# A change to a kernel

A Trainium2 kernel in raw Bass. Each change is traced through the code before it is run; then its result is given, and at the end why.

## The inputs

From the reference program:

~~~python
kernel_name = 'mk_adaln_ffn_d1_seqx_r2_5ca7ce'
_drawn_inputs = setup_inputs
def setup_inputs(seed: int=0):
    np.random.seed(seed)
    _w = jnp.asarray
    def _rec_inputs():
        import jax
        import jax.numpy as jnp
        _rk = jax.random.key(seed)
        x = -7.109e-05 + 0.9999 * jax.random.normal(jax.random.fold_in(_rk, 1), (32, 128, 2048), jnp.float32)
        _lenS = 128 - jax.random.randint(jax.random.fold_in(_rk, 7), (32,), 0, max(1, 128 // 4) + 1, jnp.int32)
        _lenS2 = 128 - jax.random.randint(jax.random.fold_in(_rk, 8), (32,), 0, max(1, 128 // 4) + 1, jnp.int32)
        itok_B_0_30 = jax.random.randint(jax.random.fold_in(_rk, 11), (32,), 0, 31, jnp.int32)
        return (x, itok_B_0_30)
    x, itok_B_0_30 = _rec_inputs()
    def _L0_cond_setup():
        import jax, jax.numpy as jnp
        import numpy as np
        B, C, D, T, S = (64, 128, 128, 2048, 32)
        key = jax.random.key(seed)
        k1, k2, k3 = jax.random.split(key, 3)
        x = jax.random.normal(k1, (B, C, T), dtype=jnp.float32)
        subjects = jax.random.randint(k2, (B,), 0, S, dtype=jnp.int64)
        weights = jax.random.normal(k3, (S, C, D), dtype=jnp.float32) * (1.0 / np.sqrt(C))
        return {'x': x, 'subjects': subjects, 'weights': weights}
    _L0_cond_all = _L0_cond_setup()
    _L0_cond_in = {k: v for k, v in _L0_cond_all.items() if k in ('weights',)}
    del _L0_cond_all
    def _L0_ffn_setup():
        import jax, jax.numpy as jnp
        import numpy as np
        BATCH, TOK, DIM, OUT = (4, 1024, 2048, 2048)
        E, R, TOP_K = (8, 16, 2)
        SCALING = 16.0 / R
        key = jax.random.key(seed)
        ks = jax.random.split(key, 6)
        return {'x': jax.random.normal(ks[0], (BATCH, TOK, DIM), dtype=jnp.float32), 'W_base': jax.random.normal(ks[1], (OUT, DIM), dtype=jnp.float32) / np.sqrt(DIM), 'b_base': jax.random.normal(ks[2], (OUT,), dtype=jnp.float32) * 0.01, 'W_gate': jax.random.normal(ks[3], (E, DIM), dtype=jnp.float32) * 0.01, 'A': jax.random.normal(ks[4], (E, R, DIM), dtype=jnp.float32) / np.sqrt(DIM), 'B': jax.random.normal(ks[5], (OUT, OUT // OUT * R * 0 + R), dtype=jnp.float32)[None].repeat(E, 0) * 0.0 + jax.random.normal(ks[5], (E, OUT, R), dtype=jnp.float32) * 0.02}
    _L0_ffn_all = _L0_ffn_setup()
    _L0_ffn_in = {k: v for k, v in _L0_ffn_all.items() if k in ('W_base', 'b_base', 'W_gate', 'A', 'B')}
    del _L0_ffn_all
    return {'x': x, 'itok_B_0_30': itok_B_0_30, 'L0_cond_weights': _L0_cond_in['weights'], 'L0_ffn_W_base': _L0_ffn_in['W_base'], 'L0_ffn_b_base': _L0_ffn_in['b_base'], 'L0_ffn_W_gate': _L0_ffn_in['W_gate'], 'L0_ffn_A': _L0_ffn_in['A'], 'L0_ffn_B': _L0_ffn_in['B']}
def setup_inputs(seed=0):
    import zlib
    import numpy as np
    out = dict(_drawn_inputs(seed))
    spreads = {}
    factors = {'L0_ffn_b_base': 8.0}
    for name, (base, spread) in spreads.items():
        noise = np.random.default_rng([zlib.crc32(name.encode()), seed]).standard_normal(out[name].shape)
        drawn = base * np.exp(spread * noise) if base else spread * noise
        out[name] = jnp.asarray(drawn.astype(out[name].dtype))
    for name, factor in factors.items():
        out[name] = (out[name] * factor).astype(out[name].dtype)
    return out
~~~

## The kernel

This version passes the check below. Parts that the changes do not touch are left out, as marked.

~~~python
from contextlib import ExitStack
import concourse.bass as bass
from concourse import mybir
P = 128
NB = 32
T = 2048
O = 2048
KC = T // P
OC = 512
NOC = O // OC
E, R = 8, 16
ER = E * R
HW = ER + E
GK = OC // P
NG = KC // GK
NW = O // P
# ... lines 17 to 24 left out
F32 = mybir.dt.float32
BF16 = mybir.dt.bfloat16
F16 = mybir.dt.float16
U32 = mybir.dt.uint32
# ... lines 29 to 40 stand in the diff
    return b * NG + (SPLIT_W + NG * NW - NG)
def adaln_ffn_kernel(nc, x, idx, w_cond, w_base, b_base, w_gate, a_lora, b_lora, out):
    with ExitStack() as ctx:
        def sb(name, shape, dt=F32):
            return ctx.enter_context(nc.sbuf_tensor(name, shape, dt))
        def bank(name):
            return ctx.enter_context(nc.psum_tensor(name, [P, OC], F32))
        def sem(name):
            return ctx.enter_context(nc.semaphore(name))
        WT = sb("WT", [P, 2, KC, O], F16)
        AT = sb("AT", [P, 2, KC, HW], F16)
        BT = sb("BT", [P, 2, O], F16)
        inv_w = sb("inv_w", [P, O], BF16)
        inv_ag = sb("inv_ag", [P, HW])
        inv_b = sb("inv_b", [P, ER])
        bias = sb("bias", [P, O])
        X = [sb("x_even", [P, T]), sb("x_odd", [P, T])]
        XP = sb("x_parts", [P, 2, T], F16)
        Y = sb("y_parts", [P, 2, KC, P], F16)
        WC = sb("w_cond", [P, P])
        WCP = sb("w_cond_parts", [P, 2, P], F16)
        spare = sb("spare", [P, T])
        scaled_acc = sb("scaled_acc", [P, OC])
        h = sb("h", [P, HW])
        hw = sb("hw", [P, E, R])
        hwT = sb("hwT", [P, 2, P], F16)
        diag = sb("diag", [P, 2, 2, P])
        ident = sb("ident", [P, P])
        ones = sb("ones", [P, P])
# ... lines 70 to 86 stand in the diff
        exps = sb("exps", [P, E])
        exp_sum = sb("exp_sum", [P, 1])
        found = sb("found", [P, E])
        first = sb("first", [P, 1])
        pick1 = sb("pick1", [P, E])
# ... lines 92 to 103 left out
        hw_scale = sb("hw_scale", [P, 1])
        hw_inv = sb("hw_inv", [P, 1])
        acc = [bank("acc0"), bank("acc1")]
        delta = [bank("delta0"), bank("delta1")]
# ... lines 108 to 124 stand in the diff
        pool_chain = sem("pool_chain")
        amax_ready = sem("amax_ready")
        amax_shared = sem("amax_shared")
        xw_scale_ready = sem("xw_scale_ready")
# ... lines 129 to 136 stand in the diff
        small_filled = sem("small_filled")
        small_hi = sem("small_hi")
        small_emptied = sem("small_emptied")
        b_reordered = sem("b_reordered")
        bt_copied = sem("bt_copied")
        bt_hi = sem("bt_hi")
        bt_parts = sem("bt_parts")
        h_ready = sem("h_ready")
        shifted_ready = sem("shifted_ready")
        exps_ready = sem("exps_ready")
        hw_ready = sem("hw_ready")
        hwT_filled = sem("hwT_filled")
        hwT_hi = sem("hwT_hi")
        hwT_ready = sem("hwT_ready")
        acc_done = sem("acc_done")
        acc_read = sem("acc_read")
        finished = sem("finished")
        dve_chain = sem("dve_chain")
        rows_w = w_base.rearrange("(n p) t -> n p t", p=P)
        a_rows = a_lora.rearrange("e r t -> (e r) t")
        b_rows = b_lora.rearrange("e (p j) r -> p e (j r)", p=P)
# ... lines 158 to 164 stand in the diff
        @block.sync
        def _(sp):
            def load_xw(b, par):
                load_x(b, par)
                load_w(b)
            def load_x(b, par):
                sp.dma_start(X[par][:, :], x[bass.ds(b, 1)].rearrange("a p t -> p (a t)")).then_inc(x_in[par], 16)
            def load_w(b):
                row = sp.value_load(idx_sb[0:1, bass.ds(b, 1)], min_val=0, max_val=w_cond.shape[0] - 1)
                if not (isinstance(b, int) and b == 0):
                    sp.wait_ge(xw_parts, b)
                sp.dma_start(WC[:, :], w_cond[bass.ds(row, 1)].rearrange("a c d -> c (a d)")).then_inc(w_in, 16)
            def store(b, par):
                for oc in range(NOC):
                    sp.wait_ge(finished, b * NOC + (oc + 1))
                    sp.dma_start(out[bass.ds(b, 1), :, oc * OC:(oc + 1) * OC].rearrange("a p t -> p (a t)"),
# ... lines 181 to 201 stand in the diff
                    sp.dma_start(stage[s], rows_w[bass.ds(q * 4 + s, 1)].rearrange("a p t -> p (a t)")
# ... lines 203 to 211 stand in the diff
            with sp.Fori(0, (NB - 4) // 2) as i:
                for b, par, n in ((i * 2 + 1, 1, i), (i * 2 + 2, 0, i + 1)):
                    store(b, par)
                    sp.wait_ge(out_done[par], (n + 1) * (16 * NOC))
                    load_xw(b + 2, par)
            store(NB - 3, 1)
            sp.wait_ge(out_done[1], 16 * NOC * (NB // 2 - 1))
# ... lines 219 to 221 left out
            for par in range(2):
                sp.wait_ge(out_done[par], 16 * NOC * NB // 2)
        @block.gpsimd
        def _(pool):
            nc.gpsimd.memset(ident[:, :], 0.0).then_inc(pool_chain, 1)
            pool.wait_ge(pool_chain, 1)
            nc.gpsimd.affine_select(out=ident[:, :], in_=ident[:, :], compare_op=ALU.not_equal, fill=1.0, base=0,
                                    pattern=[[-1, P]], channel_multiplier=1).then_inc(consts, 1)
# ... lines 230 to 249 stand in the diff
                    pool.wait_ge(xw_parts, b + 1)
                    add_bias(par)
        @block.scalar
        def _(act):
            def split_x_hi(b, par):
                act.wait_ge(xw_scale_ready, b + 1)
                nc.scalar.activation(XP[:, 0, :], X[par][:, :], ACT.Copy, scale=xw_scale[:, 0:1])
                nc.scalar.activation(WCP[:, 0, :], WC[:, :], ACT.Copy, scale=xw_scale[:, 1:2]).then_inc(xw_hi, 1)
            def split_y_hi(group, banks, j):
                act.wait_ge(tr_filled, group + j + 1)
# ... lines 260 to 270 stand in the diff
            def split_w_hi(r, group):
                for j in range(NG):
                    act.wait_ge(tr_filled, group + j + 1)
                    nc.scalar.activation(WT[:, 0, GK * j:GK * (j + 1), bass.ds(r * P, P)],
                                         chunks(ring, j), ACT.Copy).then_inc(tr_hi, 1)
            def exp_row(b):
                act.wait_ge(shifted_ready, b + 1)
# ... lines 278 to 332 stand in the diff
                exp_row(b)
                split_hwT_hi(b)
                split_x_hi(b + 1, 1 - par)
                for j in range(NG):
                    split_y_hi(group_y(b + 1), tr, j)
# ... lines 338 to 343 left out
        def _(dve):
            chain = {"base": 0, "n": 0}
            def link(ins):
                chain["n"] += 1
                ins.then_inc(dve_chain, 1)
                dve.wait_ge(dve_chain, chain["base"] + chain["n"])
            def power_of_two(dst, src, clamped):
                link(nc.vector.tensor_scalar(clamped, src, TINY, None, ALU.max))
                link(nc.vector.tensor_scalar(dst.bitcast(U32), clamped.bitcast(U32), EXP_MASK, None, ALU.bitwise_and))
            def find_x_maxima(b, par, n):
                dve.wait_ge(x_in[par], 16 * (n + 1))
                nc.vector.tensor_reduce(amax[:, 0:1], X[par][:, :], AX_X, ALU.max, apply_absolute_value=True)
                dve.wait_ge(w_in, 16 * (b + 1))
                nc.vector.tensor_reduce(amax[:, 1:2], WC[:, :], AX_X, ALU.max,
                                        apply_absolute_value=True).then_inc(amax_ready, 1)
            def scale_x(b, par):
                dve.wait_ge(amax_shared, b + 1)
                power_of_two(pow2[:, :], amax_all[:, :], clamped[:, :])
                link(nc.vector.reciprocal(rpow2[:, :], pow2[:, :]))
                nc.vector.tensor_scalar(xw_scale[:, :], rpow2[:, :], TOP, None, ALU.mult).then_inc(xw_scale_ready, 1)
                link(nc.vector.scalar_tensor_tensor(out=y_inv[:, par:par + 1], in0=pow2[:, 0:1], scalar=Y_UNIT,
                                                    in1=pow2[:, 1:2], op0=ALU.mult, op1=ALU.mult))
            def split_x_lo(b, par):
                dve.wait_ge(xw_hi, b + 1)
                nc.vector.scalar_tensor_tensor(out=XP[:, 1, :], in0=X[par][:, :], scalar=xw_scale[:, 0:1],
                                               in1=XP[:, 0, :], op0=ALU.mult, op1=ALU.subtract)
                nc.vector.scalar_tensor_tensor(out=WCP[:, 1, :], in0=WC[:, :], scalar=xw_scale[:, 1:2],
                                               in1=WCP[:, 0, :], op0=ALU.mult, op1=ALU.subtract).then_inc(xw_parts, 1)
            def split_lo(hi, dst, dst_hi, src, down=1.0):
                dve.wait_ge(tr_hi, hi + 1)
                nc.vector.scalar_tensor_tensor(out=dst, in0=src, scalar=down, in1=dst_hi,
                                               op0=ALU.mult, op1=ALU.subtract).then_inc(tr_emptied, 1)
            def split_y_lo(hi, banks, j):
                ks = slice(GK * j, GK * (j + 1))
                split_lo(hi + j, Y[:, 1, ks, :], Y[:, 0, ks, :], chunks(banks, j), Y_DOWN)
# ... lines 379 to 387 stand in the diff
                if scale_dst is None:
                    nc.vector.tensor_scalar(diag[0:p, parity, 0, :], ident[0:p, :], row_rpow2[0:p, :], TOP,
                                            ALU.mult, ALU.mult)
                else:
# ... lines 392 to 397 stand in the diff
                                                    in1=inv_ag[:, :], op0=ALU.mult, op1=ALU.mult))
                link(nc.vector.tensor_reduce(neg_max[:, :], h[:, ER:HW], AX_X, ALU.max, negate=True))
                nc.vector.tensor_scalar(shifted[:, :], h[:, ER:HW], neg_max[:, :], None,
                                        ALU.add).then_inc(shifted_ready, 1)
# ... lines 402 to 425 left out
                link(nc.vector.tensor_tensor(hw_flat, hw_flat, inv_b[:, :], ALU.mult))
                link(nc.vector.tensor_reduce(hw_max[:, :], hw_flat, AX_X, ALU.max, apply_absolute_value=True))
                power_of_two(hw_pow2[:, :], hw_max[:, :], hw_clamped[:, :])
                link(nc.vector.reciprocal(hw_rpow2[:, :], hw_pow2[:, :]))
                nc.vector.tensor_scalar(hw_inv[:, :], hw_pow2[:, :], 1.0 / TOP, None, ALU.mult)
# ... lines 431 to 491 stand in the diff
                chain["base"], chain["n"] = q * (4 * per_block) + (start - 8 * per_block), 0
# ... lines 493 to 505 stand in the diff
            def period(b, par, n):
                routing(b, par)
                split_hwT_lo(b)
# ... lines 509 to 515 stand in the diff
                    split_y_lo(split_y(b + 1), tr, j)
                finish(b, par, NOC - 1, (NOC - 1) % 2)
            start, per_row = chain["base"] + chain["n"], 26
            with dve.Fori(0, (NB - 2) // 2) as i:
                for k, (b, par, n) in enumerate(((i * 2 + 1, 1, i + 1), (i * 2 + 2, 0, i + 1))):
                    chain["base"], chain["n"] = i * (2 * per_row) + (start + k * per_row), 0
                    period(b, par, n)
                    assert chain["n"] == per_row, chain["n"]
# ... lines 524 to 530 stand in the diff
        def _(pe):
            def three(dst, lhs, rhs, start, stop):
                nc.tensor.matmul(dst, lhs[0], rhs[0], start=start, stop=False)
                nc.tensor.matmul(dst, lhs[0], rhs[1], start=False, stop=False)
                return nc.tensor.matmul(dst, lhs[1], rhs[0], start=False, stop=stop)
            def cond_group(emptied, banks, j):
                if emptied is not None:
                    pe.wait_ge(tr_emptied, emptied)
                for c in range(GK):
                    ks = slice((GK * j + c) * P, (GK * j + c + 1) * P)
                    mm = three(banks[j % len(banks)][:, c * P:(c + 1) * P], [XP[:, s, ks] for s in range(2)],
                               [WCP[:, s, :] for s in range(2)], True, True)
                mm.then_inc(tr_filled, 1)
            def lora_features(b, splits):
                for j in range(NG):
                    pe.wait_ge(tr_emptied, splits + (j + 1))
                    for k in range(GK * j, GK * (j + 1)):
                        mm = three(h_ps[:, 0:HW], [Y[:, s, k, :] for s in range(2)], [AT[:, s, k, :] for s in range(2)],
                                   k == 0, k == KC - 1)
                mm.then_inc(h_ready, 1)
            def base_step(oc, half, k):
                cols = bass.ds(oc * OC, OC)
                three(acc[half][:, :], [Y[:, s, k, :] for s in range(2)], [WT[:, s, k, cols] for s in range(2)],
                      k == 0, k == KC - 1)
            def delta_step(oc, half):
                cols = bass.ds(oc * OC, OC)
                three(delta[half][:, :], [hwT[:, s, :] for s in range(2)], [BT[:, s, cols] for s in range(2)],
# ... lines 558 to 564 stand in the diff
                if emptied is not None:
# ... lines 566 to 630 stand in the diff
                for oc in range(NOC):
                    pe.wait_ge(acc_read, b * NOC + (oc - 1))
                    for k in range(KC):
                        base_step(oc, oc % 2, k)
                        if oc == 1 and k == GK - 1:
                            pe.wait_ge(hwT_ready, b + 1)
# ... lines 637 to 662 left out
    for i, (shape, dtype) in enumerate(_OUTS):
# ... lines 664 to 669 left out
~~~

## The check

Each version is built for the chip and then run in the instruction-level simulator with its race detector on. The run must end, and the outputs must be finite and agree with the reference within bounds. A version can fail by a data race, a semaphore race, a deadlock, NaN or inf, wrong values, a read of memory that it has not written, or a refusal by the build. The simulator fills memory that was never written with NaN and refuses most reads of bytes that still belong to an earlier tile.

## Change 1, to the kernel above

~~~diff
--- before.py
+++ after.py
@@ -29,12 +29,14 @@
 I32 = mybir.dt.int32
 AX_X = mybir.AxisListType.X
 RMAX = bass.bass_isa.ReduceOp.max
-GROUP_A = NG
-GROUP_B = 2 * NG
+GROUP_W0, GROUP_Y0, GROUP_A, GROUP_B = range(0, 4 * NG, NG)
 GROUP_W = 3 * NG
+SPLIT_W0, SPLIT_Y0, SPLIT_A = range(0, 3 * NG, NG)
 SPLIT_W = 2 * NG
-FILL_A, FILL_G, FILL_GT, FILL_W, FILL_B = range(5)
-ROWS_A, ROWS_G, ROWS_W, ROWS_B = range(4)
+FILL_W0, FILL_A, FILL_G, FILL_GT, FILL_W1, FILL_B = range(6)
+FILL_W = 4
+ROWS_W0, ROWS_A, ROWS_G, ROWS_W1, ROWS_B = range(5)
+ROWS_W = 3
 def group_y(b):
     return b * NG + (GROUP_W + NG * NW - NG)
 def split_y(b):
@@ -70,17 +72,18 @@
         iota_m8 = sb("iota_m8", [P, E])
         idx_sb = sb("idx", [1, NB], I32)
         amax = sb("amax", [P, 2])
-        wait_taker = sb("wait_taker", [P, 2])
+        wait_taker = sb("wait_taker", [P, 5])
         amax_all = sb("amax_all", [P, 2])
         clamped = sb("clamped", [P, 2])
         pow2 = sb("pow2", [P, 2])
         rpow2 = sb("rpow2", [P, 2])
         xw_scale = sb("xw_scale", [P, 2])
         y_inv = sb("y_inv", [P, 2])
-        row_sum = sb("row_sum", [P, 2])
+        row_sum = sb("row_sum", [P, 4])
         row_clamped = sb("row_clamped", [P, 1])
         row_pow2 = sb("row_pow2", [P, 1])
         row_rpow2 = sb("row_rpow2", [P, 1])
+        row_scale = sb("row_scale", [P, 4])
         b_scale = sb("b_scale", [P, 1])
         neg_max = sb("neg_max", [P, 1])
         shifted = sb("shifted", [P, E])
@@ -108,17 +111,21 @@
         tr = [bank("tr0"), bank("tr1")]
         ring = tr + [acc[1], delta[1]]
         h_ps = bank("h_ps")
+        hwT_ps = h_ps[:, 2 * P:3 * P]
         small = bank("small")
         xp_f32 = XP[:, :, :].rearrange("p s t -> p (s t)").bitcast(F32)
-        stage = [X[1][:, :], bias[:, :], spare[:, :], xp_f32]
-        STAGE_A, STAGE_G, STAGE_B = range(3)
-        STAGE_BT = STAGE_B
-        b_by_column = WT[:, 1, KC - 2:KC, :].rearrange("p k o -> p (k o)").bitcast(F32)
-        discard = BT[:, 0, :]
+        stage = [X[1][:, :], xp_f32, bias[:, :], spare[:, :]]
+        STAGE_A, STAGE_B = 2, 3
+        gate_staged = BT[0:E, :, :].rearrange("p s o -> p (s o)").bitcast(F32)
+        b_by_column = WT[:, 1, 0:GK, O // 2:O].bitcast(F32)
+        b_transposed = WT[:, 0, 0:GK, O // 2:O].bitcast(F32)
+        discard_a = WT[:, 0, GK:2 * GK, O - OC:O]
+        discard_b = WT[:, 0, 2 * GK:3 * GK, O - OC:O]
         idx_in = sem("idx_in")
         x_in = [sem("x_even_in"), sem("x_odd_in")]
         w_in = sem("w_in")
         stage_in = [sem(f"stage{i}_in") for i in range(4)]
+        gate_in = sem("gate_in")
         bias_in = sem("bias_in")
         out_done = [sem("out_even_done"), sem("out_odd_done")]
         consts = sem("consts")
@@ -129,8 +136,10 @@
         xw_hi = sem("xw_hi")
         xw_parts = sem("xw_parts")
         bias_added = sem("bias_added")
+        row0_bias_added = sem("row0_bias_added")
         rows_summed = sem("rows_summed")
         rows_scale = sem("rows_scale")
+        block_scaled = sem("block_scaled")
         tr_filled = sem("tr_filled")
         tr_hi = sem("tr_hi")
         tr_emptied = sem("tr_emptied")
@@ -158,7 +167,6 @@
         bias_row = b_base.rearrange("(a o) -> a o", a=1).to_broadcast([P, O])
         NJ = O // P
         b_staged = stage[STAGE_B].rearrange("p (e j r) -> p e j r", e=E, j=NJ)
-        b_columns = b_by_column.rearrange("p (j e r) -> p e j r", e=E, j=NJ)
         def chunks(banks, j):
             return banks[j % len(banks)][:, :].rearrange("p (k n) -> p k n", k=GK)
         block = ctx.enter_context(nc.Block())
@@ -181,21 +189,18 @@
                                  X[par][:, oc * OC:(oc + 1) * OC]).then_inc(out_done[par], 16)
             sp.dma_start(idx_sb[:, :], idx.rearrange("(a b) -> a b", a=1)).then_inc(idx_in, 16)
             load_x(0, 0)
-            sp.dma_start(stage[STAGE_A], a_rows).then_inc(stage_in[STAGE_A], 16)
+            sp.dma_start(stage[0], rows_w[0]).then_inc(stage_in[0], 16)
             sp.wait_ge(idx_in, 16)
             load_w(0)
-            sp.dma_start(stage[STAGE_G][0:E, :], w_gate).then_inc(stage_in[STAGE_G], 16)
+            sp.dma_start(stage[STAGE_A], a_rows).then_inc(stage_in[STAGE_A], 16)
             sp.dma_start(stage[STAGE_B].rearrange("p (e n) -> p e n", e=E), b_rows).then_inc(stage_in[STAGE_B], 16)
-            for r in range(4):
-                if r == 0:
-                    sp.wait_ge(tr_filled, GROUP_A + NG)
-                elif r == 1:
-                    sp.wait_ge(small_filled, FILL_GT + 1)
-                elif r == 2:
-                    sp.wait_ge(bt_parts, 1)
-                else:
-                    sp.wait_ge(tr_filled, NG)
-                sp.dma_start(stage[r], rows_w[r]).then_inc(stage_in[r], 16)
+            sp.dma_start(gate_staged, w_gate).then_inc(gate_in, 16)
+            sp.wait_ge(tr_filled, GROUP_Y0 + NG)
+            sp.dma_start(stage[1], rows_w[1]).then_inc(stage_in[1], 16)
+            sp.wait_ge(tr_filled, GROUP_A + NG)
+            sp.dma_start(stage[2], rows_w[2]).then_inc(stage_in[2], 16)
+            sp.wait_ge(b_reordered, 1)
+            sp.dma_start(stage[3], rows_w[3]).then_inc(stage_in[3], 16)
             with sp.Fori(1, NW // 4) as q:
                 for s in range(4):
                     sp.wait_ge(tr_filled, q * (4 * NG) + (GROUP_W + NG * (s - 3)))
@@ -203,9 +208,9 @@
                                  ).then_inc(stage_in[s], 16)
             sp.wait_ge(tr_filled, GROUP_W + NG * (NW - 3))
             load_xw(1, 1)
-            sp.wait_ge(tr_filled, GROUP_W + NG * (NW - 2))
+            sp.wait_ge(tr_filled, GROUP_W + NG * (NW - 1))
             sp.dma_start(bias[:, :], bias_row).then_inc(bias_in, 16)
-            sp.wait_ge(bias_added, 1)
+            sp.wait_ge(row0_bias_added, 1)
             store(0, 0)
             sp.wait_ge(out_done[0], 16 * NOC)
             load_xw(2, 0)
@@ -230,20 +235,39 @@
             for e in range(E):
                 nc.gpsimd.memset(iota_m8[:, e:e + 1], float(e - E)).then_inc(consts, 1)
             nc.gpsimd.memset(ones[:, :], 1.0).then_inc(consts, 1)
+            def take_wait(col):
+                nc.gpsimd.tensor_tensor(wait_taker[:, col:col + 1], ones[:, 0:1], ones[:, 0:1], ALU.mult)
             def share_maxima(b):
                 pool.wait_ge(amax_ready, b + 1)
-                nc.gpsimd.tensor_tensor(wait_taker[:, :], amax[:, :], ones[:, 0:2], ALU.mult)
+                take_wait(4)
                 nc.gpsimd.partition_all_reduce(amax_all[:, :], amax[:, :], P, RMAX).then_inc(amax_shared, 1)
-            def add_bias(par):
-                nc.gpsimd.tensor_tensor(X[par][:, :], X[par][:, :], bias[:, :], ALU.add).then_inc(bias_added, 1)
+            def add_bias(par, added=bias_added):
+                nc.gpsimd.tensor_tensor(X[par][:, :], X[par][:, :], bias[:, :], ALU.add).then_inc(added, 1)
+            def scale_block(r, s):
+                pool.wait_ge(rows_scale, r + (ROWS_W + 1))
+                take_wait(s)
+                slot = (ROWS_W + s) % 4
+                nc.gpsimd.tensor_scalar(stage[s], stage[s], row_scale[:, slot:slot + 1], None,
+                                        ALU.mult).then_inc(block_scaled, 1)
             pool.wait_ge(consts, E + 2)
             share_maxima(0)
+            pool.wait_ge(stage_in[STAGE_B], 16)
+            for k in range(GK):
+                mm = nc.gpsimd.tensor_copy(
+                    b_by_column[:, k, :].rearrange("p (j e r) -> p e j r", j=NJ // GK, e=E),
+                    b_staged[:, :, k * (NJ // GK):(k + 1) * (NJ // GK), :])
+            mm.then_inc(b_reordered, 1)
+            scale_block(2, 2)
+            scale_block(3, 3)
+            with pool.Fori(1, NW // 4) as q:
+                for s in range(4):
+                    scale_block(q * 4 + s, s)
             share_maxima(1)
             pool.wait_ge(bias_in, 16)
-            pool.wait_ge(finished, NOC)
-            add_bias(0)
             pool.wait_ge(xw_parts, 2)
             add_bias(1)
+            pool.wait_ge(finished, NOC)
+            add_bias(0, row0_bias_added)
             with pool.Fori(0, (NB - 2) // 2) as i:
                 for b, par in ((i * 2 + 2, 0), (i * 2 + 3, 1)):
                     share_maxima(b)
@@ -260,11 +284,11 @@
                 nc.scalar.activation(Y[:, 0, GK * j:GK * (j + 1), :], chunks(banks, j),
                                      ACT.Copy, scale=Y_DOWN).then_inc(tr_hi, 1)
             def sum_rows(n, rows, junk):
-                p = rows.shape[0]
-                nc.scalar.activation(junk, rows, ACT.Abs, accum_out=row_sum[0:p, n % 2:n % 2 + 1]).then_inc(rows_summed, 1)
-            def sum_w_rows(r, s, loads, part):
+                slot = n % 4
+                nc.scalar.activation(junk, rows, ACT.Abs, accum_out=row_sum[:, slot:slot + 1]).then_inc(rows_summed, 1)
+            def sum_w_rows(n, r, s, loads, part):
                 act.wait_ge(stage_in[s], loads)
-                sum_rows(s + 1, stage[s].rearrange("p (k n) -> p k n", k=KC), WT[:, part, :, bass.ds(r * P, P)])
+                sum_rows(n, stage[s].rearrange("p (k n) -> p k n", k=KC), WT[:, part, :, bass.ds(r * P, P)])
             def copy_scales(fill, dst):
                 act.wait_ge(small_filled, fill + 1)
                 nc.scalar.copy(dst, small[:, 0:dst.shape[1]]).then_inc(small_emptied, 1)
@@ -278,55 +302,56 @@
                 nc.scalar.activation(exps[:, :], shifted[:, :], ACT.Exp, accum_out=exp_sum[:, :]).then_inc(exps_ready, 1)
             def split_hwT_hi(b):
                 act.wait_ge(hwT_filled, b + 1)
-                nc.scalar.activation(hwT[:, 0, :], small[:, 0:P], ACT.Copy).then_inc(hwT_hi, 1)
+                nc.scalar.activation(hwT[:, 0, :], hwT_ps, ACT.Copy).then_inc(hwT_hi, 1)
+            sum_w_rows(ROWS_W0, 0, 0, 16, 0)
+            split_x_hi(0, 0)
             act.wait_ge(stage_in[STAGE_A], 16)
-            sum_rows(ROWS_A, stage[STAGE_A], discard)
-            act.wait_ge(stage_in[STAGE_G], 16)
-            sum_rows(ROWS_G, stage[STAGE_G][0:E, :], BT[0:E, 1, :])
-            split_x_hi(0, 0)
-            act.wait_ge(stage_in[STAGE_B], 16)
-            nc.scalar.copy(b_columns, b_staged).then_inc(b_reordered, 1)
-            for j in range(NG):
-                split_y_hi(0, ring, j)
+            sum_rows(ROWS_A, stage[STAGE_A].rearrange("p (k n) -> p k n", k=GK), discard_a)
+            copy_scales(FILL_W0, inv_w[:, 0:P])
+            split_w_hi(0, GROUP_W0)
+            for j in range(NG):
+                split_y_hi(GROUP_Y0, ring, j)
             copy_scales(FILL_A, inv_ag[:, 0:ER])
             for j in range(NG):
                 act.wait_ge(tr_filled, GROUP_A + j + 1)
                 nc.scalar.activation(AT[:, 0, GK * j:GK * (j + 1), 0:ER], chunks(ring, j), ACT.Copy).then_inc(tr_hi, 1)
             copy_scales(FILL_G, inv_ag[:, ER:HW])
+            sum_w_rows(ROWS_W1, 1, 1, 16, 0)
             act.wait_ge(small_filled, FILL_GT + 1)
             nc.scalar.activation(AT[:, 0, :, ER:HW], small[:, 0:KC * E].rearrange("p (k e) -> p k e", k=KC),
                                  ACT.Copy).then_inc(small_hi, 1)
-            sum_w_rows(0, 0, 32, 0)
-            bt_cols = stage[STAGE_BT].rearrange("q (p j) -> q j p", j=NJ)
+            bt_cols = b_transposed.rearrange("q k (p j) -> q j k p", j=NJ)
             for j in range(NG):
                 act.wait_ge(tr_filled, GROUP_B + j + 1)
-                nc.scalar.copy(bt_cols[:, GK * j:GK * (j + 1), :], chunks(ring, j)).then_inc(bt_copied, 1)
+                nc.scalar.copy(bt_cols[:, GK * j:GK * (j + 1), :, :],
+                               chunks(ring, j).rearrange("q c (k p) -> q c k p", k=GK)).then_inc(bt_copied, 1)
             act.wait_ge(bt_copied, NG)
-            act.wait_ge(rows_summed, ROWS_W + 1)
-            sum_rows(ROWS_B, stage[STAGE_BT], discard)
-            copy_scales(FILL_W, inv_w[:, 0:P])
-            split_w_hi(0, GROUP_W)
-            sum_w_rows(1, 1, 32, 0)
-            act.wait_ge(rows_scale, ROWS_B + 1)
-            nc.scalar.activation(BT[:, 0, :], stage[STAGE_BT], ACT.Copy, scale=b_scale[:, 0:1]).then_inc(bt_hi, 1)
+            sum_rows(ROWS_B, b_transposed, discard_b)
+            copy_scales(FILL_W1, inv_w[:, P:2 * P])
+            sum_w_rows(ROWS_W + 2, 2, 2, 32, 0)
+            split_w_hi(1, GROUP_W + NG)
             copy_scales(FILL_B, inv_b[:, :])
+            sum_w_rows(ROWS_W + 3, 3, 3, 32, 0)
             exp_row(0)
-            copy_scales(FILL_W + 1 + 1, inv_w[:, P:2 * P])
-            sum_w_rows(2, 2, 32, 0)
-            split_w_hi(1, GROUP_W + NG)
-            split_hwT_hi(0)
-            copy_scales(FILL_W + 1 + 2, inv_w[:, 2 * P:3 * P])
-            sum_w_rows(3, 3, 16, 0)
-            split_w_hi(2, GROUP_W + NG * 2)
-            with act.Fori(1, NW // 4) as q:
+            def w_blocks(q, first=False):
                 for s in range(4):
                     r = q * 4 + s
-                    sum_w_rows(r, s, (q + (2 if s < 3 else 1)) * 16, 1)
-                    copy_scales(r + FILL_W, inv_w[:, bass.ds((r - 1) * P, P)])
-                    split_w_hi(r - 1, r * NG + (GROUP_W - NG))
-            copy_scales(FILL_W + NW, inv_w[:, O - P:O])
-            split_w_hi(NW - 1, GROUP_W + NG * (NW - 1))
-            split_x_hi(1, 1)
+                    sum_w_rows(ROWS_W + s, r, s, (q + (1 if s < 2 else 2)) * 16, 1)
+                    copy_scales(r + (FILL_W - 2), inv_w[:, bass.ds((r - 2) * P, P)])
+                    split_w_hi(r - 2, r * NG + (GROUP_W - 2 * NG))
+                    if first and s == 0:
+                        act.wait_ge(rows_scale, ROWS_B + 1)
+                        nc.scalar.activation(BT[:, 0, :].rearrange("p (k n) -> p k n", k=GK), b_transposed, ACT.Copy,
+                                             scale=b_scale[:, 0:1]).then_inc(bt_hi, 1)
+                        split_hwT_hi(0)
+            w_blocks(1, first=True)
+            with act.Fori(2, NW // 4) as q:
+                w_blocks(q)
+            for r in (NW - 2, NW - 1):
+                copy_scales(FILL_W + r, inv_w[:, r * P:(r + 1) * P])
+                if r == NW - 1:
+                    split_x_hi(1, 1)
+                split_w_hi(r, GROUP_W + NG * r)
             for j in range(NG):
                 split_y_hi(group_y(1), tr, j)
             def period(b, par):
@@ -379,9 +404,11 @@
             def split_w_lo(r, hi, j):
                     ks = slice(GK * j, GK * (j + 1))
                     split_lo(hi + j, WT[:, 1, ks, bass.ds(r * P, P)], WT[:, 0, ks, bass.ds(r * P, P)], chunks(ring, j))
-            def scale_of_rows(n, parity, before, p=P, scale_dst=None):
-                dve.wait_ge(rows_summed, n + 1)
-                power_of_two(row_pow2[0:p, :], row_sum[0:p, parity:parity + 1], row_clamped[0:p, :])
+            def scale_of_rows(n, summed, before, p=P, scale_dst=None):
+                slot, parity = n % 4, n % 2
+                if summed is not None:
+                    dve.wait_ge(rows_summed, summed)
+                power_of_two(row_pow2[0:p, :], row_sum[0:p, slot:slot + 1], row_clamped[0:p, :])
                 link(nc.vector.reciprocal(row_rpow2[0:p, :], row_pow2[0:p, :]))
                 for used, count in before:
                     dve.wait_ge(used, count)
@@ -392,6 +419,9 @@
                     nc.vector.tensor_scalar(scale_dst, row_rpow2[0:p, :], TOP, None, ALU.mult)
                 nc.vector.tensor_scalar(diag[0:p, parity, 1, :], ident[0:p, :], row_pow2[0:p, :], 1.0 / TOP,
                                         ALU.mult, ALU.mult).then_inc(rows_scale, 1)
+            def scale_of_w_rows(r, s, before):
+                slot = (ROWS_W + s) % 4
+                scale_of_rows(ROWS_W + s, r + ROWS_W, before, scale_dst=row_scale[:, slot:slot + 1])
             def routing(b, par):
                 dve.wait_ge(h_ready, b + 1)
                 link(nc.vector.scalar_tensor_tensor(out=h[:, :], in0=h_ps[:, 0:HW], scalar=y_inv[:, par:par + 1],
@@ -431,61 +461,71 @@
                 nc.vector.tensor_scalar(hw_flat, hw_flat, hw_rpow2[:, :], TOP, ALU.mult, ALU.mult).then_inc(hw_ready, 1)
             def split_hwT_lo(b):
                 dve.wait_ge(hwT_hi, b + 1)
-                nc.vector.scalar_tensor_tensor(out=hwT[:, 1, :], in0=small[:, 0:P], scalar=1.0, in1=hwT[:, 0, :],
+                nc.vector.scalar_tensor_tensor(out=hwT[:, 1, :], in0=hwT_ps, scalar=1.0, in1=hwT[:, 0, :],
                                                op0=ALU.mult, op1=ALU.subtract).then_inc(hwT_ready, 1)
-            def finish(b, par, oc, half):
-                cols = bass.ds(oc * OC, OC)
+            def finish_base(b, par, oc, half):
                 if not (isinstance(b, int) and b == 0):
                     dve.wait_ge(finished, b * NOC + oc)
                 dve.wait_ge(acc_done, b * NOC + oc + 1)
                 nc.vector.scalar_tensor_tensor(out=scaled_acc[:, :], in0=acc[half][:, :], scalar=y_inv[:, par:par + 1],
-                                               in1=inv_w[:, cols], op0=ALU.mult, op1=ALU.mult)
+                                               in1=inv_w[:, bass.ds(oc * OC, OC)], op0=ALU.mult, op1=ALU.mult)
+            def finish_delta(b, par, oc, half):
+                cols = bass.ds(oc * OC, OC)
                 nc.vector.scalar_tensor_tensor(out=X[par][:, cols], in0=delta[half][:, :], scalar=hw_inv[:, :],
                                                in1=X[par][:, cols], op0=ALU.mult, op1=ALU.add).then_inc(acc_read, 1)
                 dve.wait_ge(acc_read, b * NOC + oc + 1)
                 nc.vector.tensor_tensor(X[par][:, cols], X[par][:, cols], scaled_acc[:, :], ALU.add).then_inc(finished, 1)
+            def finish(b, par, oc, half):
+                finish_base(b, par, oc, half)
+                finish_delta(b, par, oc, half)
             find_x_maxima(0, 0, 0)
             dve.wait_ge(consts, E + 2)
             scale_x(0, 0)
-            scale_of_rows(ROWS_A, 0, [])
+            scale_of_rows(ROWS_W0, 1, [])
             split_x_lo(0, 0)
-            scale_of_rows(ROWS_G, 1, [], E)
-            for j in range(NG):
-                split_y_lo(0, ring, j)
+            scale_of_rows(ROWS_A, 2, [])
+            dve.wait_ge(gate_in, 16)
+            link(nc.vector.tensor_reduce(row_sum[0:E, ROWS_G:ROWS_G + 1], gate_staged, AX_X, ALU.max,
+                                         apply_absolute_value=True))
+            scale_of_rows(ROWS_G, None, [(tr_filled, GROUP_W0 + NG)], E)
+            for j in range(NG):
+                split_w_lo(0, SPLIT_W0, j)
+            for j in range(NG):
+                split_y_lo(SPLIT_Y0, ring, j)
             for j in range(NG):
                 ks = slice(GK * j, GK * (j + 1))
-                split_lo(NG + j, AT[:, 1, ks, 0:ER], AT[:, 0, ks, 0:ER], chunks(ring, j))
+                split_lo(SPLIT_A + j, AT[:, 1, ks, 0:ER], AT[:, 0, ks, 0:ER], chunks(ring, j))
+            scale_of_rows(ROWS_W1, 3, [(tr_filled, GROUP_A + NG)])
             dve.wait_ge(small_hi, 1)
             nc.vector.scalar_tensor_tensor(out=AT[:, 1, :, ER:HW],
                                            in0=small[:, 0:KC * E].rearrange("p (k e) -> p k e", k=KC), scalar=1.0,
                                            in1=AT[:, 0, :, ER:HW], op0=ALU.mult,
                                            op1=ALU.subtract).then_inc(small_emptied, 1)
-            scale_of_rows(ROWS_W, 0, [(tr_filled, GROUP_A + NG)])
-            scale_of_rows(ROWS_B, 1, [(small_filled, FILL_GT + 1)], scale_dst=b_scale[:, :])
-            for j in range(NG):
-                split_w_lo(0, SPLIT_W, j)
-            scale_of_rows(ROWS_B + 1, 0, [(tr_filled, GROUP_W + NG)])
-            dve.wait_ge(bt_hi, 1)
-            nc.vector.scalar_tensor_tensor(out=BT[:, 1, :], in0=stage[STAGE_BT], scalar=b_scale[:, :],
-                                           in1=BT[:, 0, :], op0=ALU.mult, op1=ALU.subtract).then_inc(bt_parts, 1)
+            scale_of_rows(ROWS_B, 4, [(small_filled, FILL_GT + 1)], scale_dst=b_scale[:, :])
+            scale_of_w_rows(2, 2, [(tr_filled, GROUP_W + 2 * NG)])
+            for j in range(NG):
+                split_w_lo(1, SPLIT_W + NG, j)
+            scale_of_w_rows(3, 3, [(small_filled, FILL_B + 1)])
             dve.wait_ge(small_emptied, FILL_B + 1)
             routing(0, 0)
-            for j in range(NG):
-                split_w_lo(1, SPLIT_W + NG, j)
-            scale_of_rows(ROWS_B + 2, 1, [(small_filled, FILL_B + 1)])
-            split_hwT_lo(0)
-            scale_of_rows(ROWS_B + 3, 0, [(tr_filled, GROUP_W + NG * 2)])
-            for j in range(NG):
-                split_w_lo(2, SPLIT_W + NG * 2, j)
             def w_blocks(q, first=False):
                 for s in range(4):
                     r = q * 4 + s
-                    scale_of_rows(r + ROWS_B, (s + 1) % 2, [(tr_filled, r * NG + (GROUP_W - NG))])
+                    scale_of_w_rows(r, s, [(small_filled, r + (FILL_W - 1))])
                     for j in range(NG):
-                        split_w_lo(r - 1, r * NG + (SPLIT_W - NG), j)
-                        if s == 0 and j == 0 and not first:
-                            dve.wait_ge(small_emptied, q * 4 + (FILL_W + 1 - 4))
-                            finish(0, 0, q - 2, 0)
+                        split_w_lo(r - 2, r * NG + (SPLIT_W - 2 * NG), j)
+                        if s == 1 and j == 0 and not first:
+                            dve.wait_ge(small_emptied, q * 4 + (FILL_W - 4))
+                            finish_base(0, 0, q - 2, 0)
+                    if s == 1 and not first:
+                        finish_delta(0, 0, q - 2, 0)
+                    if s == 0 and first:
+                        dve.wait_ge(bt_hi, 1)
+                        nc.vector.scalar_tensor_tensor(out=BT[:, 1, :].rearrange("p (k n) -> p k n", k=GK),
+                                                       in0=b_transposed, scalar=b_scale[:, :],
+                                                       in1=BT[:, 0, :].rearrange("p (k n) -> p k n", k=GK),
+                                                       op0=ALU.mult, op1=ALU.subtract).then_inc(bt_parts, 1)
+                        split_hwT_lo(0)
             w_blocks(1, first=True)
             start, per_block = chain["n"], 3
             with dve.Fori(2, NW // 4) as q:
@@ -493,13 +533,15 @@
                 w_blocks(q)
                 assert chain["n"] == 4 * per_block, chain["n"]
             chain["base"], chain["n"] = start + (NW - 8) * per_block, 0
+            find_x_maxima(1, 1, 0)
+            for j in range(NG):
+                split_w_lo(NW - 2, SPLIT_W + NG * (NW - 2), j)
+            scale_x(1, 1)
             for j in range(NG):
                 split_w_lo(NW - 1, SPLIT_W + NG * (NW - 1), j)
-            dve.wait_ge(small_emptied, FILL_W + 1 + NW)
+            split_x_lo(1, 1)
+            dve.wait_ge(small_emptied, FILL_W + NW)
             finish(0, 0, NOC - 2, 0)
-            find_x_maxima(1, 1, 0)
-            scale_x(1, 1)
-            split_x_lo(1, 1)
             for j in range(NG):
                 split_y_lo(split_y(1), tr, j)
             finish(0, 0, NOC - 1, 1)
@@ -509,7 +551,7 @@
                 find_x_maxima(b + 1, 1 - par, n)
                 scale_x(b + 1, 1 - par)
                 split_x_lo(b + 1, 1 - par)
-                dve.wait_ge(bias_added, b + 1)
+                dve.wait_ge(bias_added, b)
                 for oc in range(NOC - 1):
                     finish(b, par, oc, oc % 2)
                 for j in range(NG):
@@ -524,7 +566,7 @@
             chain["base"], chain["n"] = start + (NB - 2) * per_row, 0
             routing(NB - 1, 1)
             split_hwT_lo(NB - 1)
-            dve.wait_ge(bias_added, NB)
+            dve.wait_ge(bias_added, NB - 1)
             for oc in range(NOC):
                 finish(NB - 1, 1, oc, oc % 2)
         @block.tensor
@@ -558,7 +600,7 @@
                       True, True).then_inc(acc_done, 1)
             def transpose_hw(b):
                 pe.wait_ge(hw_ready, b + 1)
-                nc.tensor.transpose(small[:, 0:P], hw[:, :, :].rearrange("p e r -> p (e r)"),
+                nc.tensor.transpose(hwT_ps, hw[:, :, :].rearrange("p e r -> p (e r)"),
                                     ident[:, :]).then_inc(hwT_filled, 1)
             def spread_scales(parity, ready, emptied, p=P):
                 pe.wait_ge(rows_scale, ready)
@@ -566,65 +608,74 @@
                     pe.wait_ge(small_emptied, emptied)
                 nc.tensor.matmul(small[:, 0:p], ones[0:p, :], diag[0:p, parity, 1, 0:p],
                                  start=True, stop=True).then_inc(small_filled, 1)
-            def transpose_group(rows, parity, used, j):
+            def transpose_group(chunk, parity, used, j):
                 pe.wait_ge(*used)
                 for c in range(GK):
                     dst = ring[j][:, c * P:(c + 1) * P]
-                    chunk = rows[:, (GK * j + c) * P:(GK * j + c + 1) * P]
                     if parity is None:
-                        mm = nc.tensor.transpose(dst, chunk, ident[:, :])
+                        mm = nc.tensor.transpose(dst, chunk(j, c), ident[:, :])
                     else:
-                        mm = nc.tensor.matmul(dst, chunk, diag[:, parity, 0, :], start=True, stop=True)
+                        mm = nc.tensor.matmul(dst, chunk(j, c), diag[:, parity, 0, :], start=True, stop=True)
                 mm.then_inc(tr_filled, 1)
+            def staged(buffer):
+                return lambda j, c: buffer[:, (GK * j + c) * P:(GK * j + c + 1) * P]
+            pe.wait_ge(consts, E + 2)
+            spread_scales(ROWS_W0 % 2, ROWS_W0 + 1, None)
+            for j in range(NG):
+                transpose_group(staged(stage[0]), ROWS_W0 % 2, (rows_scale, ROWS_W0 + 1), j)
             pe.wait_ge(xw_parts, 1)
             for j in range(NG):
-                cond_group(None, ring, j)
-            pe.wait_ge(consts, E + 2)
-            spread_scales(0, ROWS_A + 1, None)
-            for j in range(NG):
-                transpose_group(stage[STAGE_A], 0, (tr_emptied, j + 1), j)
-            spread_scales(1, ROWS_G + 1, FILL_A + 1, E)
+                cond_group(SPLIT_W0 + j + 1, ring, j)
+            spread_scales(ROWS_A % 2, ROWS_A + 1, FILL_W0 + 1)
+            for j in range(NG):
+                transpose_group(staged(stage[STAGE_A]), ROWS_A % 2, (tr_emptied, SPLIT_Y0 + j + 1), j)
+            spread_scales(ROWS_G % 2, ROWS_G + 1, FILL_A + 1, E)
             pe.wait_ge(small_emptied, FILL_G + 1)
             for k in range(KC):
-                mm = nc.tensor.matmul(small[:, k * E:(k + 1) * E], stage[STAGE_G][0:E, k * P:(k + 1) * P],
-                                      diag[0:E, 1, 0, 0:E], start=True, stop=True)
+                mm = nc.tensor.matmul(small[:, k * E:(k + 1) * E], gate_staged[:, k * P:(k + 1) * P],
+                                      diag[0:E, ROWS_G % 2, 0, 0:E], start=True, stop=True)
             mm.then_inc(small_filled, 1)
             pe.wait_ge(b_reordered, 1)
             for j in range(NG):
-                transpose_group(b_by_column, None, (tr_emptied, NG + j + 1), j)
-            spread_scales(0, ROWS_W + 1, FILL_GT + 1)
-            for j in range(NG):
-                transpose_group(stage[0], 0, (bt_copied, j + 1), j)
-            lora_features(0, 0)
-            spread_scales(1, ROWS_B + 1, FILL_W + 1)
-            for r in range(1, 4):
-                if r == 2:
-                    pe.wait_ge(small_emptied, FILL_W + 2 + 1)
-                    transpose_hw(0)
-                    pe.wait_ge(hwT_ready, 1)
-                spread_scales((r + 1) % 2, ROWS_B + r + 1, FILL_W + 1 + r)
+                transpose_group(lambda j, c: b_by_column[:, j, c * P:(c + 1) * P], None,
+                                (tr_emptied, SPLIT_A + j + 1), j)
+            pe.wait_ge(small_emptied, FILL_GT + 1)
+            lora_features(0, SPLIT_Y0)
+            spread_scales(ROWS_W1 % 2, ROWS_W1 + 1, None)
+            for j in range(NG):
+                transpose_group(staged(stage[1]), ROWS_W1 % 2, (bt_copied, j + 1), j)
+            spread_scales(ROWS_B % 2, ROWS_B + 1, FILL_W1 + 1)
+            def w_block(r, s, between=lambda j: None):
+                spread_scales((ROWS_W + s) % 2, r + (ROWS_W + 1), r + FILL_W)
+                pe.wait_ge(block_scaled, r - 1)
                 for j in range(NG):
-                    transpose_group(stage[r], (r + 1) % 2, (tr_emptied, SPLIT_W + NG * (r - 1) + j + 1), j)
+                    transpose_group(staged(stage[s]), None, (tr_emptied, r * NG + (SPLIT_W - NG + j + 1)), j)
+                    between(j)
+            w_block(2, 2)
+            w_block(3, 3)
             beside = {(s, j): [] for s in range(4) for j in range(NG)}
             for k, slot in zip(range(KC), [(0, 1)] + [(s, j) for s in range(4) for j in range(NG)][1:]):
                 beside[slot].append(k)
-            with pe.Fori(1, NW // 4) as q:
+            def w_blocks(q, first=False):
                 for s in range(4):
-                    spread_scales((s + 1) % 2, q * 4 + (ROWS_B + s + 1), q * 4 + (FILL_W + 1 + s))
-                    for j in range(NG):
-                        transpose_group(stage[s], (s + 1) % 2,
-                                        (tr_emptied, q * (4 * NG) + (SPLIT_W + NG * (s - 1) + j + 1)), j)
-                        for k in beside[s, j]:
-                            base_step(q - 1, 0, k)
+                    w_block(q * 4 + s, s, lambda j: [base_step(q - 1, 0, k) for k in beside[s, j]])
+                    if first and s == 0:
+                        transpose_hw(0)
+                if first:
+                    pe.wait_ge(hwT_ready, 1)
+                    pe.wait_ge(bt_parts, 1)
                 delta_step(q - 1, 0)
+            w_blocks(1, first=True)
+            with pe.Fori(2, NW // 4) as q:
+                w_blocks(q)
             pe.wait_ge(tr_emptied, SPLIT_W + NG * NW)
-            pe.wait_ge(small_emptied, FILL_W + 1 + NW)
+            uses = {6: 0, 9: 1, 12: 2, 15: 3}
             for k in range(KC):
                 base_step(NOC - 1, 1, k)
-                if k in (9, 11, 13, 15):
-                    if k == 9:
+                if k in uses:
+                    if k == 6:
                         pe.wait_ge(xw_parts, 2)
-                    cond_group(split_y(1) + (k - 9) // 2 - 1, tr, (k - 9) // 2)
+                    cond_group(split_y(1) + uses[k] - 1, tr, uses[k])
             delta_step(NOC - 1, 1)
             def period(b, last=False):
                 lora_features(b, split_y(b))
~~~

### Trace

1. The diff, hunk by hunk.
 - Constants: new GROUP/SPLIT/FILL/ROWS numbering; W block 0 goes first.
 - Buffers: `wait_taker` 5 columns, `row_sum` 4, new `row_scale`.
 - Layout: `hwT_ps` in bank `h_ps`; `stage` reordered; gate staged in `BT`; B staging and discards in `WT`; new `gate_in`, `row0_bias_added`, `block_scaled`.
 - SP: new loads and waits, bias load, first store.
 - Pool: `take_wait`, B reorder, `scale_block`, order of the bias adds.
 - Act: row sums, B copies, `w_blocks` two blocks behind.
 - DVE: `scale_of_rows` slots, gate maximum, `finish` split in two, `w_blocks` two blocks behind, `bias_added` counts one lower.
 - PE: `hwT_ps`, `transpose_group` by chunk function, `w_block` waiting on `block_scaled`, `transpose_hw(0)` inside `w_blocks(1)`.

2. Numbering. NG=4, NW=16. GROUP_W0, Y0, A, B = 0, 4, 8, 12 and GROUP_W=12, so W1 fills groups 16..19 and W15 fills 72..75; `group_y(1)`=76 follows on. SPLIT_W0, Y0, A = 0, 4, 8 and SPLIT_W=8, so W1 is 12..15, W2 16..19, W3 20..23; `split_y(1)`=72. Fills are W0 0, A 1, G 2, GT 3, W1 4, B 5, W2 6, W3 7. `rows_summed` skips the gate, so W2 is the fifth sum, which equals `r + ROWS_W`. `rows_scale` reaches r+4 for block r. The numbering closes.

3. Is `diag` or `row_sum` overwritten too early? Parities are W0 0, A 1, G 0, W1 1, B 0, W2 1, W3 0. G waits `(tr_filled, GROUP_W0 + NG)`, W1 waits `tr_filled` 12, B waits `small_filled` 4, W2 waits `tr_filled` 20, W3 waits `small_filled` 6. Each is the last use of that parity. The four `row_sum` slots give every sum a distance of four, and Act passes a later scale's fill before reuse. The suspicion closes.

4. Stage buffers. `stage[1]` aliases `XP` and is loaded after `sp.wait_ge(tr_filled, GROUP_Y0 + NG)` = 8, when all cond matmuls are done. `stage[2]` is loaded at 12, after A, and `stage[3]` after `b_reordered`. For q=1 the waits are 16, 20, 24, 28; r=5 waits for W1's last group and r=6 for W2's. Load counts on Act are 32, 32, 48, 48 for q=1, matching the DMAs issued. The final reload of `X[1]` waits 64, the end of W12, and bias waits 72, the end of W14.

5. B layout. `b_by_column` is [P, 4, 512] in fp32, and chunk (j, c) is column group 4j+c, which the four Pool copies write. After the transpose, `b_transposed` holds o = 512k + 16p' + J, and the source split `(k p)` gives p = 32k + p', so o = 16p + J as in `b_rows`. The region is WT columns 1024 and up; its earliest junk write is block 8, in q=2. No overlap with W0..W7.

6. `hwT_ps` is columns 256..383 of `h_ps`, and h uses 0..135. The Trainium skill's PSUM page says a first matmul clears the bits of the whole bank, but the h group is complete and read before `hw_ready`, and later features follow `hwT_ready`. This access is ordered.

7. Start-up, walked for progress.
 - PE: W0, cond, A, gate, B, features, W1, spread of B.
 - Act: sum W0, split x, sum A, copy and split W0, split Y, A, copy G, sum W1, GT, B copies, sum B, copy W1, sum W2, split W1, copy B, sum W3, `exp_row(0)`.
 - DVE reaches scale W2 with `rows_summed` 5 and `tr_filled` 20, splits W1, scales W3, then runs `routing(0, 0)`, which has `small_emptied` 6.
 Each wait is met by something earlier. At this point `small_emptied` = 6 and `tr_emptied` = 4 (W0) + 4 (Y0) + 4 (A) + 4 (W1) = 16.

8. PE then runs `w_block(2, 2)`: it needs `rows_scale` 6, `small_emptied` 6, `block_scaled` 1 and `tr_emptied` 13..16. All arrive. `w_block(3, 3)` needs `rows_scale` 7, `small_emptied` 7, `block_scaled` 2 and `tr_emptied` 17..20, which is W2 copied and split.

9. Act in `w_blocks(1, first=True)`, s=0, r=4: `sum_w_rows` of W4; `copy_scales(r + (FILL_W - 2), ...)` is fill 6, W2, bringing `small_emptied` to 7; `split_w_hi(r - 2, ...)` is W2. DVE splits W2, so `tr_emptied` reaches 20 and `w_block(3, 3)` completes. Next on Act comes `if first and s == 0:` with the `bt_hi` copy (`rows_scale` 5 is met) and `split_hwT_hi(0)`, whose first line is `act.wait_ge(hwT_filled, b + 1)`, so `hwT_filled` ≥ 1.

10. Who raises `hwT_filled` to 1? `transpose_hw(0)` on PE, in `w_blocks(1, first=True)`: `w_block(q * 4 + s, s, ...)` is issued first, then `if first and s == 0: transpose_hw(0)`. So all of `w_block(4, 0)` precedes it on the PE stream.

11. What does `w_block(4, 0)` wait for? `spread_scales(..., r + (ROWS_W + 1), r + FILL_W)` gives `rows_scale` ≥ 8 and `small_emptied` ≥ 8. The eighth increment is the copy of fill 7, W3. On Act that is s=1, r=5: `copy_scales(5 + 2, ...)`, placed after `split_hwT_hi(0)`. The only other visible increment of `small_emptied` is DVE's gate write, already counted as the fourth.

12. Can anything break the loop? Act's stream cannot pass its wait on `hwT_filled`. PE stands at `small_emptied` ≥ 8 with the value 7. Even without that wait, the first transpose of block 4 needs `tr_emptied` ≥ 16 + (8 - 4 + 0 + 1) = 21, a split of W3, whose `split_w_hi(3, ...)` is also behind `split_hwT_hi(0)` on Act. DVE gives no help: after BT's low part it enters `split_hwT_lo(0)`, which waits for `hwT_hi` from the same stopped Act instruction. Pool runs on to `rows_scale` 9 (block 5) and stops. Act waits for PE, PE waits for Act: a two-engine cycle with exact counts, independent of timing.

13. Remaining places. `finish_base(q-2)` lies between the j=0 and j=1 splits of W(4q-1), and PE starts `acc[0]` only after the j=1 wait, so the read is ordered. The link counts give three per block, 12 per loop trip. `take_wait` columns and `row_scale` slots repeat every four blocks, and DVE's `small_filled` r+3 implies earlier Pool blocks are finished. For `bias_added`, row 0 has its own semaphore, so b for row b is consistent. The left-out `routing` lines precede the cycle and do not lie in it.

14. Weighing: the races looked for all close on printed waits. The certain fault is the cycle in steps 9 to 12: `split_hwT_hi(0)` on Act sits one block too early for PE's `transpose_hw(0)`. It is met in the start-up of q=1, before any output is stored. The remaining doubt is a refusal by the build over a strided `bitcast` or a Pool operand, on which the Trainium skill does not say. The forecast is a deadlock.

Verdict before the run: it deadlocks (chance of passing: 3 in 100).

### Result

The version deadlocked.

~~~text
DeadlockException: Deadlock detected!
simulate(): machine quiescent with 27 timeline(s) still parked — deadlock:
  core 0 I-1120: parked on SemWait { wait: SyncWait { sync_type: semaphore, id: 139, ant_name: Some("hwT_hi"), wait_mode: sem_ge_imm, wait_value: Some(1), wait_reg: None }, receive_overhead_ns: 7 }
  core 0 I-2322: parked on SemWait { wait: SyncWait { sync_type: semaphore, id: 129, ant_name: Some("small_emptied"), wait_mode: sem_ge_imm, wait_value: Some(8), wait_reg: None }, receive_overhead_ns: 29 }
  core 0 I-3621: parked on SemWait { wait: SyncWait { sync_type: semaphore, id: 124, ant_name: Some("tr_filled"), wait_mode: sem_ge_reg, wait_value: None, wait_reg: Some("SP_tmp_84") }, receive_overhead_ns: 0 }
  core 0 I-403: parked on SemWait { wait: SyncWait { sync_type: semaphore, id: 122, ant_name: Some("rows_scale"), wait_mode: sem_ge_reg, wait_value: None, wait_reg: Some("Pool_tmp_400") }, receive_overhead_ns: 35 }
[cut]
~~~

## Trying a fix

Steps 9 to 12 found it: `small_emptied` 8 is PE's wait in block 4, `hwT_hi` 1 is DVE's `split_hwT_lo(0)`; the message is cut before Act's line. Issuing `transpose_hw(0)` before block 4 raises `hwT_filled` and leaves Act and DVE order alone.

~~~diff
--- before.py
+++ after.py
@@ -659,7 +659,7 @@
             def w_blocks(q, first=False):
                 for s in range(4):
-                    w_block(q * 4 + s, s, lambda j: [base_step(q - 1, 0, k) for k in beside[s, j]])
                     if first and s == 0:
                         transpose_hw(0)
+                    w_block(q * 4 + s, s, lambda j: [base_step(q - 1, 0, k) for k in beside[s, j]])
                 if first:
                     pe.wait_ge(hwT_ready, 1)
~~~

After `w_block(3, 3)`, PE now needs only `hw_ready` 1, which `routing(0, 0)` supplies before DVE enters `w_blocks(1)`. Act then passes `split_hwT_hi(0)`, copies fill 7 and splits W3, so block 4 can run. No count changes, and `h_ps` has been read before `hw_ready`. The remaining risk is a race or wrong value in later code that the deadlock kept from running; the printed waits there recount cleanly. Chance of passing: 88 in 100.

The patched version passed the check.

The pass confirms that the cycle is gone and that no second fault showed; the patched version was not run on a chip. The patch cures the order itself. It puts block 4 behind nothing on DVE that block 4 did not already wait for: `spread_scales` there waits `rows_scale` 8, which DVE raises after the `hw_ready` of `routing(0, 0)`. Act and DVE keep the change's order, and no part of the change is given up.

## Why change 1 failed

The rule comes from the code: each engine's stream stops at an unmet wait, so a signal must not stand behind a wait that needs the partner to pass the wait for that signal. Before the change, PE's transpose waited for `hw_ready` from DVE and for a scale copy that Act made before `split_hwT_hi(0)`, and it preceded the next spread. A chip would hang as well, since the Trainium skill's page on debugging hangs lists unsatisfiable semaphore waits as a cause.

The trace in hindsight. Steps 9 to 12 decided it, and they hold. Step 14 describes the Act call as one block too early. The same mismatch can be read as PE's `transpose_hw(0)` standing one block too late, and that is the side the patched version moves. The `tr_emptied` 21 wait in step 12 was a second link of the same cycle; the move frees it too, since Act then reaches W3's split. Step 14's doubt about a build refusal is settled, since the program was simulated. The closures in steps 3 to 6 and 13 were not settled by the failing run, which stopped at the cycle; the pass of the patched version raised nothing against them. Step 13 named the left-out lines of `routing` and placed them before the cycle.

To carry over. When a pipeline on one engine is made to lag one more block, recheck each one-off handshake placed inside it: list the waits that the partner engine must pass before its signal, and confirm that nothing which meets them comes after the wait for that signal.
